# A change to a kernel

A Trainium2 kernel in raw Bass. Each change is traced through the code before it is run; then its result is given, and at the end why.

## The inputs

From the reference program:

~~~python
kernel_name = 'mk_xattn_ffn_d2_seqx_r4_788ec7'
~~~

The reference program's inputs, by name, type and shape:

~~~text
x: float32 [32, 128, 512]
ctx_2048: float32 [32, 128, 512]
L0_xattn_w: float32 [512]
L0_xattn_u: float32 [512]
L0_ffn_Wa: float32 [512, 1536]
L0_ffn_Wp: float32 [512, 512]
L0_ffn_w_std: float32 [16]
L0_ffn_w_rec: float32 [16]
L1_xattn_Wi: float32 [1536, 16]
L1_xattn_bi: float32 [16]
L1_xattn_Wf: float32 [1536, 16]
L1_xattn_bf: float32 [16]
L1_xattn_ln_scale: float32 [512]
L1_ffn_gate_w: float32 [512, 32]
L1_ffn_w_gate: float32 [32, 512, 192]
L1_ffn_w_up: float32 [32, 512, 192]
L1_ffn_w_down: float32 [32, 192, 512]
~~~

## The kernel

This version passes the check below. Parts that the changes do not touch are left out, as marked.

~~~python
from contextlib import ExitStack
import concourse.bass as bass
from concourse import mybir
F32 = mybir.dt.float32
BF16 = mybir.dt.bfloat16
F16 = mybir.dt.float16
U32 = mybir.dt.uint32
ALU = mybir.AluOpType
ACT = mybir.ActivationFunctionType
AX = mybir.AxisListType
P = 128
NEG = -1.0e30
K_SHIFT = 16.0
ROUND = 1.5 * 2.0 ** 23
U_CAP = 70.0
def build(nc, x, ctx_in, w, u, Wa, Wp, w_std, w_rec, Wi, bi, Wf, bf, ln_scale, gate_w, w_gate, w_up,
          w_down, out, NB=None, NE=None):
    B, T, D = x.shape
    H = w_std.shape[0]
    R = 8
    DH = D // H
    DS = DH - R
    KC = D // P
    E = gate_w.shape[1]
    INTER = w_gate.shape[2]
    I2 = INTER - P
    CAP = 2 * (B * T * 8 // E)
    assert T == P and H == 16 and DH == 32 and KC == 4 and E == 32 and INTER == 192
    nb, ne = NB or B, NE or E
    THRESH = 0.1
    QSCALE = float(DH) ** -0.5
    TOK = B * T
    GROUP = 2 * P
    SLOTS = E * CAP
    COLS = SLOTS // P
    WSC = 256.0
    acc_d = nc.dram_tensor("acc_scratch", [TOK + 3 * GROUP, D], F32, kind="Internal").ap()
    z_d = nc.dram_tensor("z_scratch", [TOK + GROUP, D], F32, kind="Internal").ap()
    slot_d = nc.dram_tensor("slot_scratch", [SLOTS + P, 2], U32, kind="Internal").ap()
    with ExitStack() as whole:
        def sem(name):
            return whole.enter_context(nc.semaphore(name))
        def sbw(name, shape, dt=F32):
            return whole.enter_context(nc.sbuf_tensor(name, shape, dt))
        ps = whole.enter_context(nc.psum_tensor("ps", [P, 8, 512], F32))
        counts = sbw("counts", [P, E], U32)
        with ExitStack() as ctx:
            def sb(name, shape, dt=F32):
                return ctx.enter_context(nc.sbuf_tensor(name, shape, dt))
# ... lines 50 to 289 left out
            KT_BANK = 0
            CT_BANK = 7
            YT_BANK = 3
            XN_BANK = 3
            Q_BANK = 5
            K_BANK = 0
            V_BANK = 1
            S_BANK = 4
            NM_BANK = 2
            SUM_BANK = 2
            O_BANK = 4
            PR_BANK = 4
            QT_BANK = 3
            G_BANK = 0
            RT_BANK = 3
            LT_BANK = 0
            LD_BANK = 4
            QK_BANK = 0
            VC_BANK = 1
            HT_BANK = 2
            EN_BANK = 5
            HB_BANK = 2
            ZT_BANK = 1
            R_BANK = 6
            EN_COL = 0
# ... lines 315 to 354 left out
                def load_x(i):
                    sp.wait_ge(x_free, 1)
                    sp.sem_inc(x_free, -1)
                    sp.dma_start(xt[:, :], x[bass.ds(i, 1)].rearrange("a p d -> p (a d)")).then_inc(x_loaded, 16)
                def load_ctx(i):
                    sp.wait_ge(ct_free, 1)
                    sp.sem_inc(ct_free, -1)
                    sp.dma_start(ct[:, :], ctx_in[bass.ds(i, 1)].rearrange("a p d -> p (a d)")).then_inc(ctx_loaded, 16)
                def store(i):
                    sp.wait_ge(x3_go, 1)
                    sp.sem_inc(x3_go, -1)
                    sp.dma_start(acc_d[bass.ds(i * P, P), :], x3[:, :]).then_inc(x3_stored, 16)
# ... lines 367 to 381 left out
            def _(pool):
# ... lines 383 to 412 left out
                def done(a):
                    a.then_inc(pool_step, 1)
                    pool.wait_ge(pool_step, 1)
                    pool.sem_inc(pool_step, -1)
                def put(t, value, base, pattern):
                    done(pool.affine_select(out=t, in_=t, compare_op=ALU.not_equal, fill=value, base=base, pattern=pattern,
                                            channel_multiplier=1))
# ... lines 420 to 460 left out
                def weigh_gg():
                    pool.wait_ge(e_ready, 1)
                    pool.sem_inc(e_ready, -1)
                    pool.tensor_tensor(gg[:, :, :], gam[:, :, :], ex[:, :, :], ALU.mult).then_inc(g_ready, 1)
                def weigh_cc():
                    pool.tensor_tensor(cc[:, :, :], zc[:, :, :], ex[:, :, :], ALU.mult).then_inc(cc_ready, 1)
                def add_past_weights():
                    pool.wait_ge(past_ready, 1)
                    pool.sem_inc(past_ready, -1)
                    pool.wait_ge(ctx_used, 1)
                    pool.sem_inc(ctx_used, -1)
                    pool.tensor_tensor(cc[:, :, 1:T], cc[:, :, 1:T], sq_[:, :, 0:T - 1], ALU.add).then_inc(den_ready, 1)
                def hold_ctx():
                    pool.tensor_copy(vTk[:, :, :], vT[:, :, :]).then_inc(pool_step, 1)
                    pool.wait_ge(pool_step, 1)
                    pool.sem_inc(pool_step, -1)
                    pool.sem_inc(vT_free, 1)
                def spread_ctx():
                    pool.wait_ge(kT2_free, 1)
                    pool.sem_inc(kT2_free, -1)
                    pool.tensor_copy(kT2[:, :, :], vTk[:, :, :]).then_inc(pool_step, 1)
                    pool.wait_ge(pool_step, 1)
                    pool.sem_inc(pool_step, -1)
                    pool.sem_inc(kT2_ready, 1)
# ... lines 485 to 493 left out
                def make_keys():
                    pool.wait_ge(pos_ready, 1)
                    pool.sem_inc(pos_ready, -1)
                    pool.tensor_scalar(kept[:, :], pos[:, :], float(CAP), None, ALU.is_lt)
                    pool.tensor_scalar(key3[:, :], pos[:, :], 0.5 - P / 2, 1.0 / P, ALU.add, ALU.mult)
                    pool.tensor_scalar(key2[:, :], pos[:, :], float(COLS), None, ALU.mult).then_inc(pool_step, 1)
                    pool.wait_ge(pool_step, 1)
                    pool.sem_inc(pool_step, -1)
                    pool.tensor_scalar(key3[:, :], key3[:, :], ROUND, None, ALU.add)
                    pool.tensor_tensor(kept[:, :], kept[:, :], sel[:, :], ALU.mult)
                    pool.tensor_tensor(key2[:, :], key2[:, :], slot1[:, :], ALU.add).then_inc(pool_step, 1)
# ... lines 505 to 513 left out
                def make_pairs():
# ... lines 515 to 520 left out
                    pool.sem_inc(pool_step, -1)
                    pool.tensor_scalar(miss[:, :], miss[:, :], -1.0, None, ALU.add)
                    pool.tensor_scalar(tok_f[:, :], tok_f[:, :], float(T), None, ALU.add).then_inc(pool_step, 1)
                    pool.wait_ge(pool_step, 1)
                    pool.sem_inc(pool_step, -1)
# ... lines 526 to 531 left out
                def store_pairs():
                    for k in range(8):
                        pool.indirect_dma_start(out=slot_d[:, :], out_offset=bass.IndirectOffsetOnAxis(ap=slots[:, k:k + 1], axis=0),
                                                in_=pair[:, k, :], in_offset=None).then_inc(pairs_stored, 16)
                pool.wait_ge(tabs_ready, 1)
                pool.sem_inc(tabs_ready, -1)
                pool.wait_ge(scratch_set, 80)
                pool.sem_inc(scratch_set, -80)
                def pairs_done(n):
                    pool.wait_ge(pairs_stored, n * (16 * 8))
# ... lines 542 to 575 left out
            def _(act):
# ... lines 577 to 592 left out
                def rstd_of(n, eps):
                    act.wait_ge((st0, st1, st2, st3)[n], 1)
                    act.sem_inc((st0, st1, st2, st3)[n], -1)
                    act.activation(lnv[n][:, :], mv[n][:, 1:2], ACT.Ln, bias=eps[:, :]).then_inc(act_step, 1)
                    act.wait_ge(act_step, 1)
                    act.sem_inc(act_step, -1)
                    act.activation(rstd[n][:, :], lnv[n][:, :], ACT.Exp, scale=-0.5).then_inc((rs0, rs1, rs2, rs3)[n], 1)
                def exp_k():
                    act.wait_ge(kT_ps, 1)
                    act.sem_inc(kT_ps, -1)
                    act.activation(ex[:, :, :].rearrange("p k t -> p (k t)"), ps[:, KT_BANK, :], ACT.Exp,
                                   bias=nshift[:, :]).then_inc(e_ready, 1)
                def vT_copy():
                    act.wait_ge(cT_ps, 1)
                    act.sem_inc(cT_ps, -1)
                    act.sem_inc(ct_free, 1)
                    act.wait_ge(vT_free, 1)
                    act.sem_inc(vT_free, -1)
                    act.activation(vT[:, :, :].rearrange("p k t -> p (k t)"), ps[:, CT_BANK, :], ACT.Copy).then_inc(vT_ready, 1)
                def xnT_copy():
                    act.wait_ge(xnT_ps, 1)
                    act.sem_inc(xnT_ps, -1)
                    act.activation(xnT[:, :, :].rearrange("p k t -> p (k t)"), ps[:, XN_BANK, :], ACT.Copy).then_inc(xnT_ready, 1)
                def q_copy():
                    act.wait_ge(q_ps, 1)
                    act.sem_inc(q_ps, -1)
                    act.activation(qs[:, :, :].rearrange("p k t -> p (k t)"), ps[:, Q_BANK, :], ACT.Copy)
                def k_copy():
                    act.wait_ge(k_ps, 1)
                    act.sem_inc(k_ps, -1)
                    act.activation(ks[:, :, :].rearrange("p k t -> p (k t)"), ps[:, K_BANK, :], ACT.Copy).then_inc(qk_ready, 1)
                def v_copy():
                    act.wait_ge(v_ps, 1)
                    act.sem_inc(v_ps, -1)
                    act.activation(vs[:, :], ps[:, V_BANK, :], ACT.Copy)
                def nmT_copy():
                    act.wait_ge(nmT_ps, 1)
                    act.sem_inc(nmT_ps, -1)
                    act.activation(nmT[:, :], ps[:, NM_BANK, 0:T], ACT.Copy).then_inc(nmT_ready, 1)
                def exps(r):
                    return act.activation(pT[:, r, :, :].rearrange("p c t -> p (c t)"), ps[:, S_BANK + r, :], ACT.Exp)
                def row_sum_inverse():
                    act.wait_ge(sum_ps, 1)
# ... lines 636 to 641 left out
                def qT_copy():
                    act.wait_ge(qT_ps, 1)
                    act.sem_inc(qT_ps, -1)
                    act.activation(qT[:, :, :].rearrange("p k t -> p (k t)"), ps[:, QT_BANK, :], ACT.Copy).then_inc(qT_ready, 1)
# ... lines 646 to 659 left out
                def efm_part():
                    act.wait_ge(fm_ready, 1)
                    act.sem_inc(fm_ready, -1)
                    act.activation(efm[:, :], fm[:, :], ACT.Exp, scale=-1.0).then_inc(efm_ready, 1)
                def rt_copy():
                    act.wait_ge(rt_ps, 1)
                    act.sem_inc(rt_ps, -1)
                    act.activation(Rt[:, :, :].rearrange("p c t -> p (c t)"), ps[:, RT_BANK, :], ACT.Copy).then_inc(spread_ready, 1)
                def lt_copy():
                    act.wait_ge(lt_ps, 1)
                    act.sem_inc(lt_ps, -1)
                    act.activation(Lt[:, :], ps[:, LT_BANK, 0:T], ACT.Copy)
                def exp_log_d(r):
                    return act.activation(dm[:, r, :, :].rearrange("p c t -> p (c t)"), ps[:, LD_BANK + r, :], ACT.Exp)
                def centred_copy():
                    act.wait_ge(vc_ps, 1)
                    act.sem_inc(vc_ps, -1)
                    act.activation(vc[:, :, 0:DH - 1], ps[:, VC_BANK, :].rearrange("p (h d) -> p h d", h=H)[:, :, 0:DH - 1],
                                   ACT.Copy).then_inc(vc_ready, 1)
                def hT_copy():
                    act.wait_ge(hT_ps, 1)
                    act.sem_inc(hT_ps, -1)
                    act.activation(hT[:, :, :].rearrange("p c t -> p (c t)"), ps[:, HT_BANK, :], ACT.Copy).then_inc(hT_ready, 1)
                def raw_heads():
                    return ps[:, HB_BANK:HB_BANK + 2, 0:8 * (DH + 1)].rearrange("p b (h e) -> p b h e", e=DH + 1)
                def head_squares():
                    act.wait_ge(raw_ps, 1)
# ... lines 687 to 692 left out
                def head_rstd():
                    act.wait_ge(hvar_ready, 1)
                    act.sem_inc(hvar_ready, -1)
                    act.activation(hlv[:, :], hvar2[:, :], ACT.Ln).then_inc(act_step, 1)
                    act.wait_ge(act_step, 1)
                    act.sem_inc(act_step, -1)
                    act.activation(hrs[:, :], hlv[:, :], ACT.Exp, scale=-0.5).then_inc(hrs_ready, 1)
                def zT_copy(i):
                    act.wait_ge(zT_ps, 1)
                    act.sem_inc(zT_ps, -1)
                    act.activation(zT[:, :, :].rearrange("p k t -> p (k t)"), ps[:, ZT_BANK, :], ACT.Copy).then_inc(zT_ready, 1)
                    act.dma_start(z_d[bass.ds(i * P, P), :], zn[:, :]).then_inc(zn_stored, 16)
                def router_exp():
                    act.wait_ge(nmx_ready, 1)
                    act.sem_inc(nmx_ready, -1)
                    act.activation(er[:, :], ps[:, R_BANK, 0:E], ACT.Exp, bias=nmx[:, :]).then_inc(er_ready, 1)
                def x1_copy():
                    act.wait_ge(x1_go, 1)
                    act.sem_inc(x1_go, -1)
                    act.activation(x1[:, :], x1n[:, :], ACT.Copy).then_inc(x1_ready, 1)
# ... lines 713 to 776 left out
            def _(pe):
                pe.wait_ge(const_ready, 1)
                pe.sem_inc(const_ready, -1)
                def turn(bank, src, signal):
                    for c in range(4):
                        m = pe.transpose(ps[:, bank, c * P:(c + 1) * P], src(c), ident[:, :])
                    m.then_inc(signal, 1)
                def k_turn():
                    pe.wait_ge(kn_ready, 1)
                    pe.sem_inc(kn_ready, -1)
                    turn(KT_BANK, lambda c: kn[:, c * P:(c + 1) * P], kT_ps)
                def ctx_turn():
                    pe.wait_ge(ctx_loaded, 16)
                    pe.sem_inc(ctx_loaded, -16)
                    turn(CT_BANK, lambda c: ct[:, c * P:(c + 1) * P], cT_ps)
                def y_turn():
                    pe.wait_ge(y_ready, 1)
                    pe.sem_inc(y_ready, -1)
                    turn(YT_BANK, lambda c: yy[:, c, :], yT_ps)
                def xn_turn():
                    pe.wait_ge(xn_ready, 1)
                    pe.sem_inc(xn_ready, -1)
                    turn(XN_BANK, lambda c: xn[:, c * P:(c + 1) * P], xnT_ps)
                def head_product(j, bank, signal):
                    for c in range(4):
                        for k in range(KC):
                            m = pe.matmul(ps[:, bank, c * T:(c + 1) * T],
                                          wqk[:, k, j, 4 * c:4 * c + 4, :].rearrange("p h d -> p (h d)"),
                                          xnT[:, k, :], start=(k == 0), stop=(k == KC - 1))
                    m.then_inc(signal, 1)
                def q():
                    head_product(0, Q_BANK, q_ps)
                def k():
                    head_product(1, K_BANK, k_ps)
                def v():
                    for k in range(KC):
                        m = pe.matmul(ps[:, V_BANK, :], xnT[:, k, :], wv[:, k, :], start=(k == 0), stop=(k == KC - 1))
                    m.then_inc(v_ps, 1)
                def masks(bank, mask):
                    for r in range(4):
                        pe.matmul(ps[:, bank + r, :], identb[:, :], mask[:, :, :].rearrange("p a t -> p (a t)"),
                                  start=True, stop=False, skip_group_check=True)
# ... lines 819 to 827 left out
                def max_turn():
                    pe.wait_ge(nm_ready, 1)
                    pe.sem_inc(nm_ready, -1)
                    pe.transpose(ps[:, NM_BANK, 0:T], nm[:, :], ident[:, :]).then_inc(nmT_ps, 1)
                def scores_turned():
                    masks(S_BANK, mask_st)
                    for c in range(4):
                        for r in range(4):
                            pe.matmul(ps[:, S_BANK + r, c * T:(c + 1) * T], ks[32 * r:32 * r + 32, c, :],
                                      qs[32 * r:32 * r + 32, c, :], start=False, stop=False, skip_group_check=True)
                def minus_max():
                    for c in range(4):
                        for r in range(4):
                            m = pe.matmul(ps[:, S_BANK + r, c * T:(c + 1) * T], pick[32 * r:32 * r + 32, c, :],
                                          nmT[32 * r:32 * r + 32, :], start=False, stop=True, skip_group_check=True)
                    m.then_inc(st_ps, 1)
                def row_sums():
                    for r in range(4):
                        m = pe.matmul(ps[32 * r:32 * r + 32, SUM_BANK, :], onesf[:, 0:DH],
                                      pT[:, r, :, :].rearrange("p c t -> p (c t)"), start=True, stop=True)
                    m.then_inc(sum_ps, 1)
# ... lines 849 to 855 left out
                def project():
                    pe.wait_ge(oT_ready, 1)
                    pe.sem_inc(oT_ready, -1)
                    for k in range(KC):
                        m = pe.matmul(ps[:, PR_BANK, :], oT[:, k, :], wp[:, k, :], start=(k == 0), stop=(k == KC - 1))
                    m.then_inc(att_ps, 1)
                def query_turn():
                    pe.wait_ge(qn_ready, 1)
                    pe.sem_inc(qn_ready, -1)
                    turn(QT_BANK, lambda c: qn[:, c * P:(c + 1) * P], qT_ps)
                def gates():
                    for j in range(2):
                        for k in range(KC):
                            m = pe.matmul(ps[0:48, G_BANK, 0:T], wg[:, j, k, :], (qT, kT2)[j][:, k, :],
                                          start=(j == 0 and k == 0), stop=(j == 1 and k == KC - 1))
                    m.then_inc(g_ps, 1)
                def spread_sums():
                    for c in range(4):
                        m = pe.matmul(ps[:, RT_BANK, c * T:(c + 1) * T], sel_r[:, c, :], nx17[:, :], start=True, stop=True)
                    m.then_inc(rt_ps, 1)
                def spread_gates():
                    pe.matmul(ps[:, LT_BANK, 0:T], sel_l[:, :], a17[:, :], start=True, stop=True).then_inc(lt_ps, 1)
# ... lines 878 to 884 left out
                def qk():
                    for c in range(4):
                        for r in range(4):
                            m = pe.matmul(ps[:, QK_BANK + r, c * T:(c + 1) * T], kT2[32 * r:32 * r + 32, c, :],
                                          qT[32 * r:32 * r + 32, c, :], start=True, stop=True)
                    m.then_inc(qk_ps, 1)
                def centre():
                    for c in range(4):
                        m = pe.matmul(ps[:, VC_BANK, c * P:(c + 1) * P], kT2[:, c, :], cmat[:, :], start=True, stop=True)
                    m.then_inc(vc_ps, 1)
                def head_sums():
                    for c in range(4):
                        for r in range(4):
                            m = pe.matmul(ps[32 * r:32 * r + 32, HT_BANK, c * T:(c + 1) * T], vc[:, 4 * c + r, :],
                                          cm[:, r, c, :], start=True, stop=True)
                    m.then_inc(hT_ps, 1)
                def max_back():
                    pe.wait_ge(efm_ready, 1)
                    pe.sem_inc(efm_ready, -1)
                    pe.transpose(ps[:, EN_BANK, EN_COL:EN_COL + H], efm[:, :], ident[0:H, 0:H])
# ... lines 905 to 912 left out
                def z_turn():
                    pe.wait_ge(zn_ready, 1)
                    pe.sem_inc(zn_ready, -1)
                    turn(ZT_BANK, lambda c: zn[:, c * P:(c + 1) * P], zT_ps)
                def router():
                    pe.wait_ge(zT_ready, 1)
                    pe.sem_inc(zT_ready, -1)
                    for k in range(KC):
                        m = pe.matmul(ps[:, R_BANK, 0:E], zT[:, k, :], gw[:, k, :], start=(k == 0), stop=(k == KC - 1))
                    m.then_inc(rl_ps, 1)
                def places():
                    pe.wait_ge(sel_ready, 1)
                    pe.sem_inc(sel_ready, -1)
                    pe.matmul(ps[:, R_BANK, 64:64 + E], ustrict[:, :], selb[:, :], start=True, stop=False)
                    pe.matmul(ps[:, R_BANK, 64:64 + E], onesb[:, :], selacc[:, :], start=False, stop=True).then_inc(pos_ps, 1)
# ... lines 928 to 1028 left out
            def _(dve):
# ... lines 1030 to 1032 left out
                dve.sem_inc(small_loaded, -64)
                dve.tensor_scalar(wpos[:, :], wch[:, :], 0.0, None, ALU.max).then_inc(dve_step, 1)
                dve.wait_ge(dve_step, 1)
                dve.sem_inc(dve_step, -1)
                dve.tensor_scalar(nwpos[:, :], wch[:, :], 0.0, -1.0, ALU.max, ALU.mult)
                dve.tensor_scalar(wneg[:, :], wch[:, :], 0.0, None, ALU.min).then_inc(dve_step, 1)
                dve.wait_ge(dve_step, 1)
                dve.sem_inc(dve_step, -1)
# ... lines 1041 to 1043 left out
                for k in range(KC):
                    dve.tensor_scalar(zc[:, k, :], steps[:, :], nwpos[:, k:k + 1], uw[:, k:k + 1], ALU.mult, ALU.add).then_inc(dve_step, 1)
                    dve.wait_ge(dve_step, 1)
                    dve.sem_inc(dve_step, -1)
                dve.tensor_scalar(zc[:, :, :], zc[:, :, :], U_CAP, None, ALU.min).then_inc(dve_step, 1)
                dve.wait_ge(dve_step, 1)
                dve.sem_inc(dve_step, -1)
                dve.sem_inc(tab_parts, 1)
                dve.tensor_scalar(hs_[:, 2, :], hs_[:, 1, :], THRESH, None, ALU.is_gt).then_inc(dve_step, 1)
                dve.wait_ge(dve_step, 1)
                dve.sem_inc(dve_step, -1)
                dve.tensor_scalar(hs_[:, 0:2, :], hs_[:, 0:2, :], 1e-8, None, ALU.max).then_inc(dve_step, 1)
                dve.wait_ge(dve_step, 1)
                dve.sem_inc(dve_step, -1)
# ... lines 1058 to 1060 left out
                for k in range(KC):
                    dve.tensor_scalar(dtab[:, k, :], onesf[:, :], decay[:, k:k + 1], None, ALU.mult).then_inc(dve_step, 1)
                    dve.wait_ge(dve_step, 1)
                    dve.sem_inc(dve_step, -1)
# ... lines 1065 to 1071 left out
                def stats(n, src):
                    dve.bn_stats(st[n][:, :], src).then_inc(dve_step, 1)
                    dve.wait_ge(dve_step, 1)
                    dve.sem_inc(dve_step, -1)
                    dve.bn_aggr(mv[n][:, :], st[n][:, :]).then_inc((st0, st1, st2, st3)[n], 1)
                def norm(n, src, dst, signal):
                    dve.wait_ge((rs0, rs1, rs2, rs3)[n], 1)
                    dve.sem_inc((rs0, rs1, rs2, rs3)[n], -1)
                    dve.tensor_scalar(dst, src, mv[n][:, 0:1], rstd[n][:, 0:1], ALU.subtract, ALU.mult).then_inc(signal, 1)
                def flat(t):
                    return t[:, :, :].rearrange("p k t -> p (k t)")
                def key_stats():
                    dve.wait_ge(x_loaded, 16)
                    dve.sem_inc(x_loaded, -16)
                    stats(0, xt[:, :])
                def key_norm():
                    norm(0, xt[:, :], kn[:, :], kn_ready)
                def past_weights():
                    dve.wait_ge(g_ready, 1)
                    dve.sem_inc(g_ready, -1)
                    dve.tensor_tensor_scan(flat(sq_), flat(dtab), flat(gg), 0.0, ALU.mult, ALU.add).then_inc(past_ready, 1)
# ... lines 1093 to 1099 left out
                def past_ctx():
                    dve.wait_ge(gv_ready, 1)
                    dve.sem_inc(gv_ready, -1)
                    dve.tensor_tensor_scan(flat(sp_), flat(dtab), flat(gv), 0.0, ALU.mult, ALU.add).then_inc(dve_step, 1)
                    dve.wait_ge(dve_step, 1)
                    dve.sem_inc(dve_step, -1)
                def add_past_ctx():
                    dve.tensor_tensor(cv[:, :, 1:T], cv[:, :, 1:T], sp_[:, :, 0:T - 1], ALU.add).then_inc(dve_step, 1)
                    dve.wait_ge(dve_step, 1)
                    dve.sem_inc(dve_step, -1)
                def wkv_inverse():
                    dve.wait_ge(den_ready, 1)
                    dve.sem_inc(den_ready, -1)
                    dve.reciprocal(rden[:, :, :], cc[:, :, :]).then_inc(dve_step, 1)
                    dve.wait_ge(dve_step, 1)
                    dve.sem_inc(dve_step, -1)
                def wkv_ratio():
                    dve.tensor_tensor(yy[:, :, :], cv[:, :, :], rden[:, :, :], ALU.mult).then_inc(y_ready, 1)
# ... lines 1118 to 1126 left out
                def row_max():
                    dve.wait_ge(s_ps, 1)
                    dve.sem_inc(s_ps, -1)
                    dve.tensor_reduce(nm[:, :].rearrange("p (r j) -> p r j", r=4)[:, :, 0:4],
                                      ps[:, S_BANK:S_BANK + 4, :].rearrange("p r (c t) -> p r c t", c=4), AX.X, ALU.max,
                                      negate=True).then_inc(nm_ready, 1)
                def divide_by_row_sums():
                    dve.wait_ge(o_ps, 1)
                    dve.sem_inc(o_ps, -1)
                    dve.wait_ge(rinv_ready, 1)
                    dve.sem_inc(rinv_ready, -1)
                    dve.tensor_tensor(flat(oT), ps[:, O_BANK, :], rinv[:, :], ALU.mult).then_inc(oT_ready, 1)
                def x2_free():
                    dve.wait_ge(x3_ready, 1)
                    dve.sem_inc(x3_ready, -1)
                    dve.sem_inc(x3_go, 1)
# ... lines 1143 to 1150 left out
                def gate_sums():
# ... lines 1152 to 1164 left out
                    dve.sem_inc(dve_step, -1)
                    dve.tensor_scalar(nx17[0:H, :], cmx[:, :], -1.0, None, ALU.mult).then_inc(m_ready, 1)
                    dve.tensor_tensor(fm[:, :], cum[:, :], cmx[:, :], ALU.add).then_inc(dve_step, 1)
                    dve.wait_ge(dve_step, 1)
                    dve.sem_inc(dve_step, -1)
                    dve.tensor_scalar(fm[:, :], fm[:, :], -50.0, None, ALU.max).then_inc(fm_ready, 1)
                def decayed_scores(r):
                    return dve.scalar_tensor_tensor(cm[:, r, :, :].rearrange("p c t -> p (c t)"), ps[:, QK_BANK + r, :], QSCALE,
                                                    dm[:, r, :, :].rearrange("p c t -> p (c t)"), ALU.mult, ALU.mult)
                def wide(t, n):
                    return t[:, :].unsqueeze(2).to_broadcast([P, H, n])
                def normalizer():
                    dve.wait_ge(nabs_ready, 1)
# ... lines 1178 to 1198 left out
                def third_stats():
                    stats(3, x3[:, :])
                def third_norm():
                    dve.wait_ge(zn_stored, 16)
                    dve.sem_inc(zn_stored, -16)
                    norm(3, x3[:, :], zn[:, :], zn_ready)
                def router_max():
                    dve.wait_ge(rl_ps, 1)
                    dve.sem_inc(rl_ps, -1)
                    dve.tensor_reduce(nmx[:, :], ps[:, R_BANK, 0:E], AX.X, ALU.max, negate=True).then_inc(nmx_ready, 1)
                def choose():
# ... lines 1210 to 1216 left out
                    dve.sem_inc(dve_step, -1)
                    dve.tensor_scalar(sel[:, :], er2[:, :], 0.0, None, ALU.is_lt)
                    dve.tensor_scalar(selb[:, :], er2[:, :], 0.0, None, ALU.is_lt).then_inc(sel_ready, 1)
                def take_places():
                    dve.wait_ge(pos_ps, 1)
                    dve.sem_inc(pos_ps, -1)
                    dve.tensor_copy(pos[:, :], ps[:, R_BANK, 64:64 + E]).then_inc(pos_ready, 1)
                    dve.tensor_tensor(selacc[:, :], selacc[:, :], selb[:, :], ALU.add)
# ... lines 1225 to 1321 left out
                for k in range(KC):
# ... lines 1323 to 1339 left out
                    dve.sem_inc(dve_step, -1)
                    dve.tensor_scalar(wqk[:, k, 0, :, :], wqk[:, k, 0, :, :], QSCALE, None, ALU.mult).then_inc(dve_step, 1)
                    dve.wait_ge(dve_step, 1)
                    dve.sem_inc(dve_step, -1)
# ... lines 1344 to 1371 left out
        with ExitStack() as ctx:
            def sb(name, shape, dt=F32):
                return ctx.enter_context(nc.sbuf_tensor(name, shape, dt))
            NGRP = CAP // GROUP
            USUAL = NGRP // 2 + 1
            YBUF = 3
# ... lines 1378 to 1383 left out
            dh = sb("dh", [P, 2, 2, D], F16)
            dl = sb("dl", [P, 2, 2, D], F16)
            slot_t = sb("slot_t", [P, COLS, 2], U32)
            rows_now = sb("rows_now", [P, 2], U32)
            wts_now = sb("wts_now", [P, 2])
            m_add = sb("m_add", [P, YBUF, 2], U32)
            xg = [sb(f"xg{b}", [P, 2, D]) for b in range(USUAL)]
            xh = sb("xh", [P, KC, GROUP], F16)
            xl = sb("xl", [P, KC, GROUP], F16)
            s1 = sb("s1", [P, GROUP])
            s2 = sb("s2", [I2, GROUP])
            h1 = sb("h1", [P, GROUP])
            h2 = sb("h2", [I2, GROUP])
            hh1 = sb("hh1", [P, GROUP], F16)
            hx2 = sb("hx2", [P, GROUP], F16)
            hl1 = sb("hl1", [P, GROUP], F16)
            y = sb("y", [P, YBUF, 2, D])
            w_loaded = sem("w_loaded")
            w_staged = sem("w_staged")
            hi_ready = sem("hi_ready")
            hi_down_ready = sem("hi_down_ready")
            slots_loaded = sem("slots_loaded")
            wh_ready0 = sem("wh_ready0")
            wh_ready1 = sem("wh_ready1")
            landed = [sem(f"rows_landed{b}") for b in range(USUAL)]
            rows_free = [sem(f"rows_free{b}") for b in range(USUAL)]
            rows_ps_act = sem("rows_ps_act")
            rows_ps_dve = sem("rows_ps_dve")
            xh_low_k = sem("xh_low_k")
            xh_low_k_pe = sem("xh_low_k_pe")
            xh_high_k_pe = sem("xh_high_k_pe")
            xl_ready = sem("xl_ready")
            gate2_ps = sem("gate2_ps")
            gate_ps = sem("gate_ps")
            up_ps = sem("up_ps")
            s2_ready = sem("s2_ready")
            s_ready = sem("s_ready")
            hx2_ready = sem("hx2_ready")
            hh1_ready = sem("hh1_ready")
            hl1_ready = sem("hl1_ready")
            y_ps = sem("y_ps")
            wy_ready = [sem(f"wy_ready{h}") for h in range(2)]
            added = [[sem(f"added{k}_{h}") for h in range(2)] for k in range(YBUF)]
            copied = sem("copied")
            id_ready = sem("id_ready")
            slots_ready = sem("slots_ready")
            all_added = sem("all_added")
            wh_ready = (wh_ready0, wh_ready1)
            block2 = ctx.enter_context(nc.Block())
            PARTS = ((0, 2 * P, 0, P), (2 * P, 2 * INTER, P, INTER))
            def in_parts(t, j, c0, c1):
                return t[:, j, :, c0:c1].rearrange("p k (s n) -> p k s n", s=2)
            def pairs_of_experts(eng, expert):
                with nc.Fori(0, ne // 2 - 1, engines=[eng.engine], hint_back_edge=True) as i:
                    for j in range(2):
                        expert(2 * i + j, j, True)
                for j in range(2):
                    expert(ne - 2 + j, j, j == 0)
            def count_of(eng, e):
                return eng.value_load(counts[0:1, bass.ds(e, 1)], min_val=1, max_val=CAP)
            def y_buffer(g):
                return YBUF - 1 if g == 0 else g % 2
            def written_out_groups(eng, n, group):
                for g in range(2, USUAL):
                    with eng.If(n > g * GROUP):
                        group(g, g)
                with eng.If(n > USUAL * GROUP):
                    group(USUAL, 2)
                    with eng.Fori(USUAL + 1, NGRP) as g:
                        with eng.If(n > g * GROUP):
                            group(g, 3)
            @block2.sync
            def _(sp):
                def load(e):
                    for n, src in enumerate((w_gate, w_up)):
                        sp.dma_start(wst[:, :, n, :], src[bass.ds(e, 1)].rearrange("a (k p) n -> p (a k) n", p=P)).then_inc(w_loaded, 16)
                    v_ = w_down[bass.ds(e, 1)].rearrange("a i d -> (a i) d")
                    sp.dma_start(wdst[:, 0, :], v_[0:P, :]).then_inc(w_loaded, 16)
                    sp.dma_start(wdst[0:I2, 1, :], v_[P:INTER, :]).then_inc(w_loaded, 16)
                sp.dma_start(slot_t[:, :, :], slot_d[0:SLOTS, :].rearrange("(p s) c -> p s c", p=P)).then_inc(slots_loaded, 16)
                load(0)
                with sp.Fori(1, ne) as e:
                    sp.wait_ge(w_staged, 1)
                    sp.sem_inc(w_staged, -1)
                    load(e)
                sp.wait_ge(w_staged, 1)
                sp.sem_inc(w_staged, -1)
                sp.wait_ge(all_added, 1)
                sp.sem_inc(all_added, -1)
                sp.dma_start(out.rearrange("b t d -> (b t) d"), acc_d[0:TOK, :]).then_inc(copied, 16)
                sp.wait_ge(copied, 16)
            @block2.gpsimd
            def _(pool):
                def gather(b, rows):
                    pool.wait_ge(rows_free[b], 1)
                    pool.sem_inc(rows_free[b], -1)
                    for h in range(2):
                        pool.indirect_dma_start(out=xg[b][:, h, :], out_offset=None, in_=z_d[:, :],
                                                in_offset=bass.IndirectOffsetOnAxis(ap=rows(h), axis=0)).then_inc(landed[b], 16)
                n_added = [pool.alloc_register(f"n_scattered{k}") for k in range(YBUF)]
                for k in range(YBUF):
                    pool.reg_mov(n_added[k], 0)
                def scatter(k, h):
                    pool.indirect_dma_start(out=acc_d[:, :], out_offset=bass.IndirectOffsetOnAxis(ap=m_add[:, k, h:h + 1], axis=0),
                                            in_=y[:, k, h, :], in_offset=None, compute_op=ALU.add).then_inc(added[k][h], 16)
                def add_rows(k):
                    pool.reg_add(n_added[k], n_added[k], 16)
                    for h in range(2):
                        pool.wait_ge(wy_ready[h], 1)
                        pool.sem_inc(wy_ready[h], -1)
                        scatter(k, h)
                def first_scatter(k):
                    pool.reg_add(n_added[k], n_added[k], 16)
                    for h in range(2):
                        scatter(k, h)
                def earlier_experts_added():
                    n_ = [pool.snap(n_added[k], min_val=16, max_val=16 * (E * NGRP + 2)) for k in range(YBUF)]
                    for k in range(YBUF):
                        for h in range(2):
                            pool.wait_ge(added[k][h], n_[k])
                def gather_group(e, g, b):
                    col = e * (CAP // P) + 2 * g
                    gather(b, lambda h: slot_t[:, col + h, 0:1])
                def expert(e):
                    n = pool.value_load(counts[0:1, e:e + 1], min_val=1, max_val=CAP)
                    with pool.If(n > 2 * GROUP):
                        gather_group(e, 2, 2)
                    add_rows(y_buffer(0))
                    with pool.If(n > 3 * GROUP):
                        gather_group(e, 3, 3)
                    earlier_experts_added()
                    add_rows(y_buffer(1))
                    if e + 1 < ne:
                        gather_group(e + 1, 0, 0)
                    with pool.If(n > 2 * GROUP):
                        with pool.If(n > 4 * GROUP):
                            gather_group(e, 4, 4)
                        add_rows(y_buffer(2))
                    if e + 1 < ne:
                        gather_group(e + 1, 1, 1)
                    with pool.If(n > 3 * GROUP):
                        with pool.If(n > USUAL * GROUP):
                            gather_group(e, USUAL, 2)
                        add_rows(y_buffer(3))
                    for g in range(4, USUAL + 1):
                        with pool.If(n > g * GROUP):
                            add_rows(y_buffer(g))
                    for g in range(USUAL + 1, NGRP):
                        with pool.If(n > g * GROUP):
                            gather_group(e, g, 3)
                            add_rows(y_buffer(g))
                pool.memset(zero_i[:, :], 0.0)
                for t_ in (hh1, hx2, hl1):
                    pool.memset(t_[:, :], 0.0)
                pool.memset(dh[:, 1, :, :], 0.0)
                pool.memset(dl[:, 1, :, :], 0.0)
                pool.memset(y[:, :, :, :], 0.0)
                pool.memset(wts_now[:, :], 0.0)
                for n, t_ in enumerate((rows_now[:, :], m_add[:, 0, :], m_add[:, 1, :], m_add[:, 2, :])):
                    pool.iota(t_.bitcast(mybir.dt.int32), pattern=[[P, 2]], base=TOK + n % 3 * GROUP, channel_multiplier=1).then_inc(pool_step, 1)
                    pool.wait_ge(pool_step, 1)
                    pool.sem_inc(pool_step, -1)
                pool.affine_select(out=ident[:, :], in_=zero_i[:, :], compare_op=ALU.not_equal, fill=1.0, base=0,
                                   pattern=[[-1, P]], channel_multiplier=1).then_inc(pool_step, 1)
                pool.wait_ge(pool_step, 1)
                pool.sem_inc(pool_step, -1)
                pool.sem_inc(id_ready, 2)
                for b in range(USUAL):
                    pool.sem_inc(rows_free[b], 1)
                first_scatter(y_buffer(0))
                pool.wait_ge(slots_loaded, 16)
                pool.sem_inc(slots_loaded, -16)
                pool.sem_inc(slots_ready, 1)
                gather_group(0, 0, 0)
                gather_group(0, 1, 1)
                first_scatter(1)
                first_scatter(0)
                for e in range(ne):
                    expert(e)
                add_rows(y_buffer(0))
            @block2.tensor
            def _(pe):
                n_landed = [pe.alloc_register(f"n_landed{b}") for b in range(USUAL)]
                for b in range(USUAL):
                    pe.reg_mov(n_landed[b], 0)
                def turn(b):
                    pe.reg_add(n_landed[b], n_landed[b], 32)
                    pe.wait_ge(landed[b], pe.snap(n_landed[b], min_val=32, max_val=32 * E * NGRP))
                    for bank, signal in ((0, rows_ps_act), (1, rows_ps_dve)):
                        for n in range(2):
                            k = 2 * bank + n
                            for h in range(2):
                                c0 = n * GROUP + h * P
                                m = pe.transpose(ps[:, bank, c0:c0 + P], xg[b][:, h, k * P:(k + 1) * P], ident[:, :])
                        m.then_inc(signal, 1)
                def down(j, b=None):
                    pe.wait_ge(hx2_ready, 2)
                    pe.sem_inc(hx2_ready, -2)
                    for h in range(2):
                        o, t = ps[:, 5 + h, :], slice(h * P, h * P + P)
                        m = pe.matmul(o, hx2[:, t], dh[:, j, 1, :], start=True, stop=False)
                        if h == 0 and b is not None:
                            m.then_inc(rows_free[b], 1)
                        pe.matmul(o, hx2[0:I2, t], dl[0:I2, j, 1, :], start=False, stop=False)
                    pe.wait_ge(hh1_ready, 1)
                    pe.sem_inc(hh1_ready, -1)
                    for h in range(2):
                        o, t = ps[:, 5 + h, :], slice(h * P, h * P + P)
                        pe.matmul(o, hh1[:, t], dh[:, j, 0, :], start=False, stop=False)
                        pe.matmul(o, hh1[:, t], dl[:, j, 0, :], start=False, stop=False)
                    pe.wait_ge(hl1_ready, 1)
                    pe.sem_inc(hl1_ready, -1)
                    for h in range(2):
                        o, t = ps[:, 5 + h, :], slice(h * P, h * P + P)
                        pe.matmul(o, hl1[:, t], dh[:, j, 0, :], start=False, stop=True).then_inc(y_ps, 1)
                def gate_up(j):
                    def with_xh(c0, dst):
                        for k in range(KC):
                            pe.matmul(ps[:, dst, 0:GROUP], wh[:, j, k, c0:c0 + P], xh[:, k, :], start=(k == 0), stop=False)
                            pe.matmul(ps[:, dst, 0:GROUP], wl[:, j, k, c0:c0 + P], xh[:, k, :], start=False, stop=False)
                    def with_xl(c0, dst, signal):
                        for k in range(KC):
                            m = pe.matmul(ps[:, dst, 0:GROUP], wh[:, j, k, c0:c0 + P], xl[:, k, :], start=False,
                                          stop=(k == KC - 1))
                        m.then_inc(signal, 1)
                    pe.wait_ge(xh_low_k_pe, 1)
                    pe.sem_inc(xh_low_k_pe, -1)
                    pe.wait_ge(xh_high_k_pe, 1)
                    pe.sem_inc(xh_high_k_pe, -1)
                    with_xh(2 * P, 3)
                    with_xh(0, 2)
                    pe.wait_ge(xl_ready, 1)
                    pe.sem_inc(xl_ready, -1)
                    with_xl(2 * P, 3, gate2_ps)
                    with_xl(0, 2, gate_ps)
                    with_xh(P, 4)
                    with_xl(P, 4, up_ps)
                def expert(e, j, more):
                    turn(0)
                    down(1 - j, 0)
                    pe.wait_ge(wh_ready[j], 1)
                    pe.sem_inc(wh_ready[j], -1)
                    gate_up(j)
                    def group(g, b):
                        turn(b)
                        down(j, b)
                        gate_up(j)
                    group(1, 1)
                    n = count_of(pe, e)
                    written_out_groups(pe, n, group)
                pe.wait_ge(id_ready, 1)
                pe.sem_inc(id_ready, -1)
                pe.sem_inc(hx2_ready, 2)
                pe.sem_inc(hh1_ready, 1)
                pe.sem_inc(hl1_ready, 1)
                pairs_of_experts(pe, expert)
                down(1)
            @block2.scalar
            def _(act):
                n_added = [act.alloc_register(f"n_added{k}") for k in range(YBUF)]
                for k in range(YBUF):
                    act.reg_mov(n_added[k], 0)
                def split_gate_up(j):
                    act.wait_ge(w_loaded, 64)
                    act.sem_inc(w_loaded, -64)
                    for c0, c1, n0, n1 in PARTS:
                        a = act.activation(in_parts(wh, j, c0, c1), wst[:, :, :, n0:n1], ACT.Copy, scale=WSC)
                    a.then_inc(hi_ready, 1)
                def split_down(j):
                    act.activation(dh[:, j, 0, :], wdst[:, 0, :], ACT.Copy, scale=WSC)
                    act.activation(dh[I2:2 * I2, j, 1, :], wdst[0:I2, 1, :], ACT.Copy, scale=WSC)
                    act.activation(dh[0:I2, j, 1, :], wdst[0:I2, 1, :], ACT.Copy, scale=WSC).then_inc(hi_down_ready, 1)
                def all_scattered(k):
                    act.reg_add(n_added[k], n_added[k], 16)
                    n_ = act.snap(n_added[k], min_val=16, max_val=16 * (E * NGRP + 2))
                    for h in range(2):
                        act.wait_ge(added[k][h], n_)
                def weigh(k):
                    all_scattered(k)
                    act.activation(m_add[:, k, :], rows_now[:, :], ACT.Copy)
                    for h in range(2):
                        act.wait_ge(y_ps, 1)
                        act.sem_inc(y_ps, -1)
                        act.activation(y[:, k, h, :], ps[:, 5 + h, :], ACT.Copy, scale=wts_now[:, h:h + 1])\
                           .then_inc((wy_ready[0], act_step)[h], 1)
                    act.wait_ge(act_step, 1)
                    act.sem_inc(act_step, -1)
                    act.sem_inc(wy_ready[1], 1)
                def note(col):
                    act.activation(rows_now[:, :], slot_t[:, bass.ds(col, 2), 0], ACT.Copy)
                    act.activation(wts_now[:, :], slot_t[:, bass.ds(col, 2), 1].bitcast(F32), ACT.Copy).then_inc(act_step, 1)
                    act.wait_ge(act_step, 1)
                    act.sem_inc(act_step, -1)
                def group(col, k, split=None):
                    act.wait_ge(rows_ps_act, 1)
                    act.sem_inc(rows_ps_act, -1)
                    act.activation(xh[:, 0:2, :], ps[:, 0, :].rearrange("p (k t) -> p k t", k=2), ACT.Copy).then_inc(xh_low_k, 1)
                    if split is not None:
                        split()
                    weigh(k)
                    note(col)
                    act.wait_ge(gate2_ps, 1)
                    act.sem_inc(gate2_ps, -1)
                    act.activation(s2[:, :], ps[0:I2, 3, 0:GROUP], ACT.Silu, scale=1.0 / WSC).then_inc(s2_ready, 1)
                    act.wait_ge(gate_ps, 1)
                    act.sem_inc(gate_ps, -1)
                    act.activation(s1[:, :], ps[:, 2, 0:GROUP], ACT.Silu, scale=1.0 / WSC).then_inc(s_ready, 1)
                def expert(e, j, more):
                    c0 = e * (CAP // P)
                    group(c0, y_buffer(0), (lambda: split_gate_up(1 - j)) if more else None)
                    group(c0 + 2, y_buffer(1), (lambda: split_down(1 - j)) if more else None)
                    n = count_of(act, e)
                    with act.Fori(1, NGRP // 2) as two:
                        for g in range(2):
                            with act.If(n > two * (2 * GROUP) + g * GROUP):
                                group(c0 + two * 4 + 2 * g, y_buffer(2 + g))
                act.preload_act_table_set("silu_and_others")
                split_gate_up(0)
                split_down(0)
                act.wait_ge(id_ready, 1)
                act.sem_inc(id_ready, -1)
                act.wait_ge(slots_ready, 1)
                act.sem_inc(slots_ready, -1)
                pairs_of_experts(act, expert)
                weigh(y_buffer(0))
                for k in range(YBUF):
                    all_scattered(k)
                act.sem_inc(all_added, 1)
            @block2.vector
            def _(dve):
                def split_low(j):
                    dve.wait_ge(hi_ready, 1)
                    dve.sem_inc(hi_ready, -1)
                    for c0, c1, n0, n1 in PARTS:
                        dve.scalar_tensor_tensor(in_parts(wl, j, c0, c1), wst[:, :, :, n0:n1], WSC, in_parts(wh, j, c0, c1),
                                                 ALU.mult, ALU.subtract)
                def split_low_down(j):
                    dve.wait_ge(hi_down_ready, 1)
                    dve.sem_inc(hi_down_ready, -1)
                    dve.scalar_tensor_tensor(dl[:, j, 0, :], wdst[:, 0, :], WSC, dh[:, j, 0, :], ALU.mult, ALU.subtract)
                    dve.scalar_tensor_tensor(dl[0:I2, j, 1, :], wdst[0:I2, 1, :], WSC, dh[0:I2, j, 1, :],
                                             ALU.mult, ALU.subtract).then_inc(dve_step, 1)
                    dve.wait_ge(dve_step, 1)
                    dve.sem_inc(dve_step, -1)
                    dve.sem_inc(wh_ready[j], 1)
                    dve.sem_inc(w_staged, 1)
                def gated(up, s, hi, hi_signal, full, low, low_signal):
                    dve.scalar_tensor_tensor(hi, up, 1.0 / WSC, s, ALU.mult, ALU.mult).then_inc(hi_signal, 1)
                    dve.scalar_tensor_tensor(full, up, 1.0 / WSC, s, ALU.mult, ALU.mult).then_inc(dve_step, 1)
                    dve.wait_ge(dve_step, 1)
                    dve.sem_inc(dve_step, -1)
                    dve.tensor_tensor(low, full, hi, ALU.subtract).then_inc(low_signal, 1)
                def group(split=None):
                    dve.wait_ge(rows_ps_dve, 1)
                    dve.sem_inc(rows_ps_dve, -1)
                    dve.tensor_copy(xh[:, 2:4, :], ps[:, 1, :].rearrange("p (k t) -> p k t", k=2)).then_inc(xh_high_k_pe, 1)
                    dve.wait_ge(xh_low_k, 1)
                    dve.sem_inc(xh_low_k, -1)
                    dve.sem_inc(xh_low_k_pe, 1)
                    dve.tensor_tensor(xl[:, 0:2, :], ps[:, 0, :].rearrange("p (k t) -> p k t", k=2), xh[:, 0:2, :],
                                      ALU.subtract).then_inc(dve_step, 1)
                    dve.wait_ge(dve_step, 1)
                    dve.sem_inc(dve_step, -1)
                    dve.tensor_tensor(xl[:, 2:4, :], ps[:, 1, :].rearrange("p (k t) -> p k t", k=2), xh[:, 2:4, :],
                                      ALU.subtract).then_inc(xl_ready, 1)
                    if split is not None:
                        split()
                    dve.wait_ge(s2_ready, 1)
                    dve.sem_inc(s2_ready, -1)
                    gated(ps[I2:2 * I2, 3, 0:GROUP], s2[:, :], hx2[0:I2, :], hx2_ready, h2[:, :], hx2[I2:2 * I2, :], hx2_ready)
                    dve.wait_ge(s_ready, 1)
                    dve.sem_inc(s_ready, -1)
                    dve.wait_ge(up_ps, 1)
                    dve.sem_inc(up_ps, -1)
                    gated(ps[:, 4, 0:GROUP], s1[:, :], hh1[:, :], hh1_ready, h1[:, :], hl1[:, :], hl1_ready)
                def expert(e, j, more):
                    group((lambda: split_low(1 - j)) if more else None)
                    group((lambda: split_low_down(1 - j)) if more else None)
                    n = count_of(dve, e)
                    written_out_groups(dve, n, lambda g, b: group())
                split_low(0)
                split_low_down(0)
                pairs_of_experts(dve, expert)
_INS = ['x', 'ctx_2048', 'L0_xattn_w', 'L0_xattn_u', 'L0_ffn_Wa', 'L0_ffn_Wp', 'L0_ffn_w_std', 'L0_ffn_w_rec',
        'L1_xattn_Wi', 'L1_xattn_bi', 'L1_xattn_Wf', 'L1_xattn_bf', 'L1_xattn_ln_scale', 'L1_ffn_gate_w',
        'L1_ffn_w_gate', 'L1_ffn_w_up', 'L1_ffn_w_down']
def kernel(**inputs):
    import numpy as _np
    import concourse.bacc as _bacc
    from concourse import mybir as _mybir
    from concourse.bass_utils import run_bass_kernel_spmd as _run
    nc = _bacc.Bacc("TRN2", target_bir_lowering=False, num_devices=1)
    arrays, args = {}, []
    for name in _INS:
        a = _np.ascontiguousarray(inputs[name])
        arrays[f"in_{name}_dram"] = a
        args.append(nc.dram_tensor(f"in_{name}_dram", a.shape, _mybir.dt.from_np(a.dtype), kind="ExternalInput").ap())
    out = nc.dram_tensor("out_0_dram", (32, 128, 512), _mybir.dt.float32, kind="ExternalOutput").ap()
    build(nc, *args, out)
    r = _run(nc, [arrays], core_ids=[0])
    return r.results[0]["out_0_dram"]
~~~

## The check

Each version is built for the chip and then run in the instruction-level simulator with its race detector on. The run must end, and the outputs must be finite and agree with the reference within bounds. A version can fail by a data race, a semaphore race, a deadlock, NaN or inf, wrong values, a read of memory that it has not written, or a refusal by the build. The simulator fills memory that was never written with NaN and refuses most reads of bytes that still belong to an earlier tile.

## Change 1, to the kernel above

~~~diff
--- before.py
+++ after.py
@@ -1584,7 +1584,7 @@
                         m = pe.matmul(o, hx2[:, t], dh[:, j, 1, :], start=True, stop=False)
                         if h == 0 and b is not None:
                             m.then_inc(rows_free[b], 1)
-                        pe.matmul(o, hx2[0:I2, t], dl[0:I2, j, 1, :], start=False, stop=False)
+                        pe.matmul(o, hx2[:, t], dl[:, j, 1, :], start=False, stop=False)
                     pe.wait_ge(hh1_ready, 1)
                     pe.sem_inc(hh1_ready, -1)
                     for h in range(2):
@@ -1733,7 +1733,7 @@
                     dve.wait_ge(dve_step, 1)
                     dve.sem_inc(dve_step, -1)
                     dve.tensor_tensor(low, full, hi, ALU.subtract).then_inc(low_signal, 1)
-                def group(split=None):
+                def group(split=None, look=None):
                     dve.wait_ge(rows_ps_dve, 1)
                     dve.sem_inc(rows_ps_dve, -1)
                     dve.tensor_copy(xh[:, 2:4, :], ps[:, 1, :].rearrange("p (k t) -> p k t", k=2)).then_inc(xh_high_k_pe, 1)
@@ -1746,6 +1746,7 @@
                     dve.sem_inc(dve_step, -1)
                     dve.tensor_tensor(xl[:, 2:4, :], ps[:, 1, :].rearrange("p (k t) -> p k t", k=2), xh[:, 2:4, :],
                                       ALU.subtract).then_inc(xl_ready, 1)
+                    n = look() if look is not None else None
                     if split is not None:
                         split()
                     dve.wait_ge(s2_ready, 1)
@@ -1756,11 +1757,12 @@
                     dve.wait_ge(up_ps, 1)
                     dve.sem_inc(up_ps, -1)
                     gated(ps[:, 4, 0:GROUP], s1[:, :], hh1[:, :], hh1_ready, h1[:, :], hl1[:, :], hl1_ready)
+                    return n
                 def expert(e, j, more):
                     group((lambda: split_low(1 - j)) if more else None)
-                    group((lambda: split_low_down(1 - j)) if more else None)
-                    n = count_of(dve, e)
+                    n = group((lambda: split_low_down(1 - j)) if more else None, lambda: count_of(dve, e))
                     written_out_groups(dve, n, lambda g, b: group())
+                dve.memset(dl[I2:2 * I2, 0, 1, :], 0.0)
                 split_low(0)
                 split_low_down(0)
                 pairs_of_experts(dve, expert)
~~~

### Trace

1. Hunks in order.
 - `down`: the second matmul of part 1 changes from `hx2[0:I2, t]`, `dl[0:I2, j, 1, :]` to all 128 partitions, output banks 5 and 6.
 - `group` on the vector engine gains `look`; it is called after the `xl_ready` instruction and before `split()`, and its result is returned.
 - `expert` on the vector engine takes `n` from the second `group` instead of from a `count_of` after it.
 - A `dve.memset(dl[I2:2 * I2, 0, 1, :], 0.0)` is added before `split_low(0)`.

2. Sizes. INTER = 192, so I2 = 64. The new operands are [128, 128] and [128, 512], both F16. The output is 512 fp32 columns, one bank. The contraction grows from 64 to 128 rows, which the 128-row array holds. Both operands start at partition 0, so this is legal.

3. What do the new 64 rows add? `hx2[64:128]` holds the low part (`full - hi`), and `dh[64:128, j, 1]` is a copy of the weights for it. The old sum was hi·dh + lo·dh + hi·dl. The new one adds lo·`dl[64:128, j, 1]`. It is unchanged only if those rows are zero and lo is finite. lo already feeds the first matmul, so a non-finite lo would already spoil the result.

4. Who writes `dl[64:128, 1, 1, :]`? `pool.memset(dl[:, 1, :, :], 0.0)` covers all partitions of j = 1. The only later writer of part 1 is `split_low_down`, with `dl[0:I2, j, 1, :]`, rows 0 to 63. The zeros stay for all 32 experts.

5. Is that memset ordered before the first read? Expert 0 runs `down(1 - j, 0)` = `down(1, 0)`. The tensor engine has passed `pe.wait_ge(id_ready, 1)`. The pool raises `id_ready` after four `iota` and one `affine_select` completion waits that follow the memsets on its queue. Each Q7 core takes its share of instructions in order and completion needs all eight, so the later completions cover the memset. Rows 64 to 127 are the same instruction whose rows 0 to 63 were read before.

6. Who writes `dl[64:128, 0, 1, :]`? Only the new memset. Before it these bytes had no writer in this block, so it is needed. It is a zero fill of 64 partitions from partition 64, 512 F16 elements each, legal on this engine.

7. Does anything signal the memset? It has no `then_inc`. The first reader with j = 0 is `down(0, 1)` in `group(1, 1)` of expert 0, after `pe.wait_ge(wh_ready[0], 1)`. That increment follows `split_low(0)` and both `split_low_down(0)` instructions, the last of which is waited on through `dve_step`. The Vector queue is strict FIFO as the Trainium skill's PSUM page states, and the waited-on completion comes several instructions after the memset. The store of `dl[:, 0, 0, :]` is published the same way. No later instruction touches the memset's bytes, and the pool's memset covers only index 1, so the two do not overlap.

8. Is the low half of `hx2` complete at the new read? `pe.wait_ge(hx2_ready, 2)` needs both increments of `gated`, one for rows 0:64 and one for 64:128. For the first call, the pool's memset of `hx2` precedes `id_ready`, and the tensor engine supplies the 2 itself.

9. Could the vector engine overwrite `hx2` during the wider read? Its next `gated` waits for `s2_ready`, hence for `gate2_ps`, raised by a matmul issued after `down`. Matmuls complete in program order, so the read is over. `rows_free[b]` concerns `xg`, untouched here.

10. Is the earlier count load safe? `counts` is filled before this block and nothing printed in block 2 writes it. The load takes no semaphore, so moving it ahead of `split()` creates no wait. `look` runs once, in the second group: for i = 0, j = 0 it reads counts[0]; for the middle trip i = 7, j = 1, counts[15]; for the tail, counts[30] and counts[31]. Nothing in the vector `group`, `split_low_down` or `gated` writes a register, so `n` still holds for `written_out_groups`.

11. Do branches still agree? Tensor, scalar and pool engines compare the same count with the same multiples of GROUP. In the last expert `more` is false, so `split` is None while `look` is still given, and `n` is defined. Groups from `written_out_groups` pass neither argument and return None, unused.

12. Weighing. No semaphore count changes. The riskiest new access is the read of `dl[64:128, 0, 1, :]`; the memset followed by the `wh_ready[0]` chain closes it, and the pool's memset closes index 1. A pass is forecast.

Verdict before the run: it passes the check (chance of passing: 95 in 100).

### Result

The version passed the check. It also gave the right result on a Trainium2 chip.

## Why change 1 passed

A near version read memory that it had not written, or went out of bounds:

~~~text
RuntimeError: Attempt to read data for sbuf tensor dl (id: 156) accessed memory that's potentially conflicting with
  - wqk (line 49, 
~~~

From that version to this one:

~~~diff
--- before.py
+++ after.py
@@ -1763,4 +1763,5 @@
                     n = group((lambda: split_low_down(1 - j)) if more else None, lambda: count_of(dve, e))
                     written_out_groups(dve, n, lambda g, b: group())
+                dve.memset(dl[I2:2 * I2, 0, 1, :], 0.0)
                 split_low(0)
                 split_low_down(0)
~~~

The widened matmul `pe.matmul(o, hx2[:, t], dl[:, j, 1, :], ...)` reads rows 64 to 127 of `dl`. For j = 1, `pool.memset(dl[:, 1, :, :], 0.0)` fills them. For j = 0, the splits write part 1 of `dl` only through `dl[0:I2, j, 1, :]`, so the sole writer of those rows is `dve.memset(dl[I2:2 * I2, 0, 1, :], 0.0)`. It stands ahead of `split_low(0)` and `split_low_down(0)`. The latter waits on `dve_step`, then raises `wh_ready[0]`, which the tensor engine awaits before the first `down(0, 1)`. The zero rows add nothing to the sum, so the values are unchanged.

The near version differs by that memset alone. Its run stopped on a read of `dl` "potentially conflicting with" `wqk`, a tensor of the earlier block whose space `dl` evidently reuses. The cut message gives no index, but the one differing line points to `dl[64:128, 0, 1, :]`.

The deciding rule, most reads are refused unless every byte read was first written under its own tensor, comes from the check and the message. On a chip the near version (not run there) would likely multiply the low halves of `hx2` by leftover bytes and give wrong sums.

The trace in hindsight. The forecast was right. Step 6 decided it: the new memset is the only writer of `dl[64:128, 0, 1, :]`, and step 7 ordered it through `wh_ready[0]`. One sentence of step 7 is false: "No later instruction touches the memset's bytes". The matmul in `down(0, ...)` reads them for every expert with j = 0; what holds is that no later instruction writes them. Steps 4 and 5 hold on recount: one pool memset, four `iota`, one `affine_select`. Step 10's indices 0, 15, 30 and 31 are also right. Step 10 takes `counts` as filled in the earlier block, whose writing lines are left out; the passing run supports it. The pass also settles the earlier count load and the wider operands, on the simulator and on the chip.

To carry over. When a matmul operand is widened from part of the partitions to all of them in a double-buffered tensor, find for each buffer index who writes the added rows, and follow that write to the semaphore the first reader awaits.
